# A change to a kernel

A Trainium2 kernel in raw Bass. Each change is traced through the code before it is run; then its result is given, and at the end why.

## The kernel

This version passes the check below. Parts that the changes do not touch are left out, as marked.

~~~python
from contextlib import ExitStack
import numpy as np
import concourse.bass as bass
import concourse.mybir as mybir
F32 = mybir.dt.float32
F32R = mybir.dt.float32r
ALU = mybir.AluOpType
ACT = mybir.ActivationFunctionType
AX = mybir.AxisListType
C, H, W = 64, 56, 56
HW = H * W
G, CPG = 8, 8
EPS = 1e-5
NCH = 7
NX = 4
CH = HW // NCH
EARLY = 8
NT = 25
HALF_KEYS = 24
PAIR = 2 * NT - 1
QC = 392
PIECES = ((0, 3), (3, 6), (6, 8))
NP = len(PIECES)
GROUPS = [range(a, b) for a, b in ((0, 4), (4, 8), (8, 12), (12, 16), (16, 19), (19, 22), (22, 25))]
LAST_GROUPS = GROUPS[:-1] + [range(22, 24), range(24, 25)]
BATCHES = [range(0, 7), range(7, 13), range(13, 19), range(19, 25)]
RING = 10
HALF = 1536
POOL_OF = (2, 2, 2, 2, 2, 1, 0)
POOLED = [t for g, (r, m) in enumerate(zip(GROUPS, POOL_OF)) for t in (r[:m] if g else r[1:1 + m])]
POOLED_IN = 5
LAT = 60
SHARE = 21
CENTRE_FIRST = (3, 4, 5, 0, 1, 2, 6, 7, 8)
SUM = -1
def base(n):
    return PAIR * (n // 2) + (NT - 1) * (n % 2)
def keys_of(n, t):
    return t if n % 2 == 0 else t - 1 if t else HALF_KEYS
def tiles_of(s):
    p, r = divmod(s, PAIR)
    return ([(2 * p, r)] if r < NT else []) + ([(2 * p + 1, r - NT + 1)] if r >= NT - 1 else [])
def groups(n, n_img):
    return LAST_GROUPS if n == n_img - 1 else GROUPS
def group_of(n, t, n_img):
    return next(g for g, r in enumerate(groups(n, n_img)) if t in r)
class Fill:
    def __init__(self, kind, n, i, j, first, last, n_img):
        self.kind, self.n, self.i, self.j, self.first, self.last = kind, n, i, j, first, last
        tiles = BATCHES[i] if kind == "g" else groups(n, n_img)[i]
        width = {"g": 1, "o": 2, "z": 4}[kind]
        tiles = [t for t in tiles if kind != "z" or t not in POOLED]
        if kind == "z" and i == POOLED_IN:
            tiles.append(SUM)
        self.units = [[(t, h) for h in range(width)] for t in tiles]
# ... lines 56 to 70 left out
    fills, ended, cleared = [], {}, {}
# ... lines 72 to 76 left out
    cur, at, mode = None, 0, 0
    cols = {"S": 128, "g": 128, "o": 64, "z": 32}
    def units_at(f, after):
        t, h = f.units[after][0]
        return end_add.get((f.n, POOLED[-1], f.j), inf) + LAT if t == SUM else 0.0
# ... lines 82 to 216 left out
def layer0(nc, ctx, memory, a, x, yd, hld, n_img):
    def sb(name, shape, dt=F32):
        return memory.enter_context(nc.sbuf_tensor("l0_" + name, shape, dt))
    def sem(name):
        return ctx.enter_context(nc.semaphore("l0_" + name))
    X2 = [sb(f"X2{i}", [128, HW]) for i in range(NX)]
    XH = [sb(f"XH{i}", [128, CH], F32R) for i in range(2)]
    XX = [sb(f"XX{i}", [128, CH], F32R) for i in range(4)]
    P2 = [sb(f"P2{i}", [128, 2, CH]) for i in range(3)]
    XB = [sb(f"XB{i}", [128, 4, CH]) for i in range(3)]
    U = [sb(f"U{i}", [128, 4, CH]) for i in range(3)]
    self_ = sb("self", [128, 3, 128])
    sel = sb("sel", [128, 3, 128], F32R)
    R = sb("R", [128, 32])
# ... lines 231 to 235 left out
    WT = sb("WT", [128, 2, 128])
# ... lines 237 to 240 left out
    YO = [sb(f"YO{i}", [128, HW]) for i in range(2)]
    TH = sb("TH", [128, HW // 4])
    HO = [sb(f"HO{i}", [128, HW // 4], F32R) for i in range(2)]
    LO = [sb(f"LO{i}", [128, HW // 4], F32R) for i in range(2)]
    SEL = memory.enter_context(nc.psum_tensor("l0_SEL", [128, 2, 2, 512], F32))
    TY = [memory.enter_context(nc.psum_tensor(f"l0_TY{i}", [128, 512], F32)) for i in range(4)]
    s_c = sem("c")
    s_ld = [sem(f"ld{i}") for i in range(NX)]
    s_st = [sem(f"st{i}") for i in range(2)]
    s_th = sem("th")
    s_hl = [sem(f"hl{i}") for i in range(2)]
    v_w = sem("vw")
    v_wt = sem("vwt")
    p_w = sem("pw")
    p_sel = sem("psel")
    p_t = sem("pt")
    p_y = sem("py")
    a_s = sem("as")
    g_m = sem("gm")
    g_x = sem("gx")
    g_h = sem("gh")
    v_t = sem("vt")
    NU = NCH * n_img
    def t_use(u, j):
        return 4 * u + j + max(0, u - 1)
    def y_use(u):
        return 4 * min(u + 2, NU) + u
    def cols(u):
        return slice((u % NCH) * CH, (u % NCH + 1) * CH)
    def stored(e):
        for n in range(max(0, n_img - 2), n_img):
            e.wait_ge(s_st[n % 2], 64 * (n // 2 + 1))
            e.wait_ge(s_hl[n % 2], 128 * (n // 2 + 1))
    def read(e):
        e.wait_ge(a_s, 3 * NU)
        e.wait_ge(v_t, y_use(NU - 1) + 1)
    def sync(e, early):
        def load(n):
            if n >= NX:
                e.wait_ge(g_x, NCH * (n - NX + 1))
            for b in range(4):
                c = 32 * (b // 2)
                e.dma_start(X2[n % NX][32 * b:32 * b + 32, :], x[n, c:c + 32]).then_inc(s_ld[n % NX], 16)
        def split_out(n):
            e.wait_ge(g_h, 2 * n + 2)
            for part, t in enumerate((HO[n % 2], LO[n % 2])):
                for j in range(4):
                    w = slice(HW // 4 * j, HW // 4 * (j + 1))
                    e.dma_start(hld[n, part, :, w], t[32 * j:32 * j + 32, :].bitcast(F32)).then_inc(s_hl[n % 2], 16)
        load(0)
        for k in range(2):
            e.dma_start(be3[64 * k:64 * k + 64, :, :].rearrange("p m c -> p (m c)"),
                        a["be3"][k].partition_broadcast(64)).then_inc(s_c, 16)
        for dst, src in ((W3[:, :, :], a["W3"]), (W2[:, :, :], a["W2"]), (self_[:, :, :], a["sel"]), (Mm[:, :], a["Mm"])):
            e.dma_start(dst, src).then_inc(s_c, 16)
        for n in range(1, min(NX, n_img)):
            load(n)
        for n in range(n_img):
            e.wait_ge(v_t, y_use(NCH * n + NCH - 1) + 1)
            if n >= 1:
                e.wait_ge(g_h, 2 * n)
            for j in range(4):
                w = slice(HW // 4 * j, HW // 4 * (j + 1))
                for m in range(2):
                    e.dma_start(TH[32 * j + 16 * m:32 * j + 16 * m + 16, :], YO[n % 2][32 * m:32 * m + 16, w])\
                     .then_inc(s_th, 16)
            for m in range(4):
                e.dma_start(yd[n, 16 * m:16 * m + 16], YO[n % 2][32 * m:32 * m + 16, :]).then_inc(s_st[n % 2], 16)
            if n + NX < n_img:
                load(n + NX)
            if n >= 1:
                split_out(n - 1)
            if n == min(EARLY, n_img - 1):
                for i in range(min(2, n_img - 1)):
                    e.wait_ge(s_st[i], 64)
                    e.wait_ge(s_hl[i], 128)
                early()
        split_out(n_img - 1)
        stored(e)
    def gpsimd(e):
        def masked(u):
            n = u // NCH
            if u % NCH == 0:
                e.wait_ge(s_ld[n % NX], 64 * (n // NX + 1))
            if u >= 2:
                e.wait_ge(g_x, u - 1)
            e.tensor_scalar(XH[u % 2][:, :], X2[n % NX][:, cols(u)], vec[:, 1:2], 0.0, ALU.mult, ALU.add)\
             .then_inc(g_m, 1)
        def parts(u):
            e.wait_ge(g_m, u + 1)
            if u >= 4:
                e.wait_ge(p_sel, 3 * (u - 3))
            e.tensor_tensor(XX[u % 4][:, :], X2[(u // NCH) % NX][:, cols(u)], XH[u % 2][:, :].bitcast(F32),
                            ALU.subtract).then_inc(g_x, 1)
        def split(n):
            e.wait_ge(s_th, 128 * (n + 1))
            if n >= 2:
                e.wait_ge(s_hl[n % 2], 128 * (n // 2))
            e.tensor_copy(HO[n % 2][:, :], TH[:, :]).then_inc(g_h, 1)
            e.wait_ge(g_h, 2 * n + 1)
            e.tensor_tensor(LO[n % 2][:, :], TH[:, :], HO[n % 2][:, :].bitcast(F32), ALU.subtract).then_inc(g_h, 1)
        e.wait_ge(s_c, 16 * 12)
        masked(0)
        for u in range(NU):
            if u + 1 < NU:
                masked(u + 1)
            parts(u)
            n, r = divmod(u - 12, NCH)
            if r == 0 and n >= 0:
                split(n)
        for n in range(max(0, (NU - 1 - 12) // NCH + 1), n_img):
            split(n)
    def scalar(e, roots):
        for dst, src in ((W1[:, :, :], a["W1"]), (vec[:, :], a["vec"]), (R[:, :], a["R"]), (bias[:, :], a["bias"])):
            e.dma_start(dst, src).then_inc(s_c, 16)
        for k in range(2):
            e.dma_start(be2[64 * k:64 * k + 64, :, :].rearrange("p m c -> p (m c)"),
                        a["be2"][k].partition_broadcast(64)).then_inc(s_c, 16)
        roots()
        for u in range(NU):
            e.wait_ge(p_sel, 3 * u + 1)
            if u >= 3:
                e.wait_ge(p_t, 2 * (u - 2))
            e.activation(P2[u % 3][:, :, :], SEL[:, (3 * u) % 2, :, 0:CH], ACT.Square, bias=vec[:, 0:1])\
             .then_inc(a_s, 1)
            for k in range(2):
                e.wait_ge(p_sel, 3 * u + 2 + k)
                if u >= 3 and k == 0:
                    e.wait_ge(v_t, t_use(u - 3, 3) + 1)
                e.activation(XB[u % 3][:, k::2, :], SEL[:, (3 * u + 1 + k) % 2, :, 0:CH], ACT.Copy).then_inc(a_s, 1)
    def vector(e):
        k = [0]
        def link(ins):
            ins.then_inc(v_w, 1)
            k[0] += 1
            e.wait_ge(v_w, k[0])
# ... lines 377 to 391 left out
        def outer(u, j):
            e.wait_ge(p_t, 2 * u + j // 2 + 1)
            e.wait_ge(a_s, 3 * u + 2 + j % 2)
            if u >= 3:
                e.wait_ge(p_y, u - 2)
            e.tensor_tensor(U[u % 3][:, j, :], TY[t_use(u, j) % 4][:, 0:CH], XB[u % 3][:, j, :], ALU.mult)\
             .then_inc(v_t, 1)
        def close(u):
            n = u // NCH
            e.wait_ge(p_y, u + 1)
            if u % NCH == 0 and n >= 2:
                e.wait_ge(s_st[n % 2], 64 * (n // 2))
                e.wait_ge(s_th, 128 * (n - 1))
            e.tensor_scalar(YO[n % 2][:, cols(u)], TY[y_use(u) % 4][:, 0:CH], bt[:, 0:1], None, ALU.add)\
             .then_inc(v_t, 1)
        for u in range(NU):
            for j in range(4):
                outer(u, j)
            if u >= 1:
                close(u - 1)
        close(NU - 1)
    def tensor(e):
        def select(u, s):
            i = 3 * u + s
            if s == 0:
                e.wait_ge(g_x, u + 1)
            if i >= 2:
                e.wait_ge(a_s, i - 1)
            for h in range(2):
                r = slice(64 * h, 64 * h + 64)
                ins = e.matmul(SEL[:, i % 2, h, 0:CH], sel[r, s, :], XX[u % 4][r, :], start=True, stop=True)
            ins.then_inc(p_sel, 1)
        def products(u, h):
            if h == 0:
                e.wait_ge(a_s, 3 * u + 1)
            k = t_use(u, 2 * h + 1)
            if k >= 4:
                e.wait_ge(v_t, k - 3)
            for j in range(2):
                r = slice(64 * j, 64 * j + 64)
                ins = e.matmul(TY[t_use(u, 2 * h + j) % 4][:, 0:CH], WT[r, h, :], P2[u % 3][r, h, :],
                               start=True, stop=True)
            ins.then_inc(p_t, 1)
        def sums(u):
            e.wait_ge(v_t, max(t_use(u, 3) + 1, y_use(u) - 3))
            for m in range(4):
                ins = e.matmul(TY[y_use(u) % 4][32 * m:32 * m + 32, 0:CH], R[:, :], U[u % 3][:, m, :],
                               start=True, stop=True)
            ins.then_inc(p_y, 1)
        e.wait_ge(v_wt, 1)
        e.matmul(TY[0][:, 0:256], Mm[:, :], W3[:, :, :].rearrange("p m c -> p (m c)"), start=True, stop=True)\
         .then_inc(p_w, 1)
        for s in range(3):
            select(0, s)
        e.wait_ge(v_wt, 2)
        for u in range(NU):
            ahead = u + 1 < NU
            if ahead:
                select(u + 1, 0)
            products(u, 0)
            if ahead:
                select(u + 1, 1)
            products(u, 1)
            if ahead:
                select(u + 1, 2)
            if u >= 1:
                sums(u - 1)
        sums(NU - 1)
    return sync, gpsimd, scalar, vector, tensor, stored, read
def build(nc, a, out, n_img):
    x = a["x"].rearrange("n c h w -> n c (h w)")
    out = out.rearrange("n c h w -> n c (h w)")
    yd = nc.dram_tensor("yd", (n_img, C, HW), F32, kind="Internal").ap()
    hld = nc.dram_tensor("hld", (n_img, 2, 32, HW), F32, kind="Internal").ap()
    pe_order, dve_order, pool_order, fills, ended, _ = plan(n_img)
    total = PAIR * n_img // 2
    index = {(f.kind, f.n, f.i, f.j): k for k, f in enumerate(fills)}
    ctx = ExitStack()
    with ctx:
        def sb(name, shape, dt=F32):
            return ctx.enter_context(nc.sbuf_tensor("at_" + name, shape, dt))
        def sem(name):
            return ctx.enter_context(nc.semaphore("at_" + name))
        THM = [sb(f"THM{i}", [128, HW], F32R) for i in range(2)]
        THS = sb("THS", [128, 2 * HALF], F32R)
        THL = sb("THL", [128, 2, 128], F32R)
        YT = [sb(f"YT{i}", [65, 896]) for i in range(2)]
        GT = [sb(f"GT{i}", [128, NT, C]) for i in range(2)]
        ZC = sb("ZC", [98, 32])
        MX = sb("MX", [128, 4, NP])
        NM = sb("NM", [128, 4])
        ZS = sb("ZS", [128, 4])
        RZ = sb("RZ", [128, 4])
        ones = sb("ones", [128, 3, 32])
        WG = sb("WG", [65, C])
        bn1 = sb("bn1", [65, 5, C])
        bn2 = sb("bn2", [128, 5])
        bq = sb("bq", [128, 5])
        w9 = sb("w9", [128, 9])
# ... lines 491 to 495 left out
        ACC = sb("ACC", [128, 4, QC])
        ZACC = sb("ZACC", [128, 2, QC])
        OUTB = sb("OUTB", [128, HW // 2])
        CIN = sb("CIN", [128, 30, 58])
        ZB = sb("ZB", [128, 30, 56])
        ZP = sb("ZP", [128, HW])
        last = n_img - 1
        OUTL = GT[1 - last % 2][:, :, :].rearrange("p t c -> p (t c)")[:, 0:HW // 2]
        CINL = ZP[:, 0:30 * 58].rearrange("p (r w) -> p r w", w=58)
        spread = THL[:, :, :].bitcast(F32).rearrange("p i (k c) -> p (i k) c", c=64)
        PS = ctx.enter_context(nc.psum_tensor("at_S", [128, 2, 3, 512], F32))
        AV = [ctx.enter_context(nc.psum_tensor(f"at_AV{i}", [128, 512], F32)) for i in range(2)]
        att = nc.dram_tensor("att", (2, C, HW), F32, kind="Internal").ap()
        zd = nc.dram_tensor("zd", (2, HW), F32, kind="Internal").ap()
        rzd = nc.dram_tensor("rzd", (2, HW), F32, kind="Internal").ap()
        s_c = sem("c")
        s_thm = [sem(f"thm{i}") for i in range(2)]
        s_ths = [sem(f"ths{i}") for i in range(2)]
        s_thl = sem("thl")
        s_yt = [sem(f"yt{i}") for i in range(2)]
# ... lines 516 to 518 left out
        s_ep = sem("ep")
        s_out = sem("out")
        g_ms = sem("gms")
        g_w = sem("gw")
        g_done = sem("gdone")
        g_cl = sem("gcl")
        g_fin = sem("gfin")
        s_ol = sem("ol")
        s_halo = sem("halo")
        v_rl = sem("vrl")
        v_ol = sem("vol")
        v_sc = sem("vsc")
        v_bd = sem("vbd")
        pe_b = sem("peb")
        g_add = sem("gadd")
        a_sq = sem("asq")
        v_w = sem("vw")
        v_wt = sem("vwt")
        v_ms = sem("vms")
        v_nm = sem("vnm")
        v_fin = sem("vfin")
        v_m = sem("vm")
        v_r = sem("vr")
        v_ev = sem("vev")
        v_rc = sem("vrc")
        pe_s = sem("pes")
# ... lines 545 to 548 left out
        def added(n, t, h):
            return 2 * (len(POOLED) * n + POOLED.index(t)) + h + 1
        def ready_at(n):
            return ended[index["o" if n == last else "z", n, len(groups(n, n_img)) - 1, 3 if n == last else 1]]
        def yt_of(k):
            if k in (2, 3):
                return THM[1][0:65, 896 * (k - 2):896 * (k - 1)].bitcast(F32)
            return YT[k % 2][:, :]
        @block.sync
        def _(e):
            def thm(n):
                if n >= 2:
                    e.wait_ge(pe_s, NP * (base(n - 2) + NT))
                elif n == 1:
                    e.wait_ge(pe_f, index["g", 0, 3, 0] + 1)
                for blk in range(4):
                    e.dma_start(THM[n % 2][32 * blk:32 * blk + 32, :].bitcast(F32), hld[n, blk % 2]).then_inc(s_thm[n % 2], 16)
            def ths(n, h):
                lo, hi = (0, HALF) if h == 0 else (HALF, 2 * HALF)
                if n >= 1:
                    e.wait_ge(pe_s, NP * (base(n - 1) + (n - 1) % 2 + (12 if h == 0 else 24)))
                for blk in range(4):
                    e.dma_start(THS[32 * blk:32 * blk + 32, lo:hi].bitcast(F32), hld[n, blk // 2, :, lo:hi])\
                     .then_inc(s_ths[h], 16)
            def thl(n):
                if n >= 2:
                    e.wait_ge(pe_s, NP * (PAIR * (n // 2 - 1) + NT))
                i = n % 2
                for blk in range(4):
                    e.dma_start(THL[32 * blk:32 * blk + 32, i, 64 * i:64 * i + 64].bitcast(F32),
                                hld[n, blk // 2, :, 2 * HALF:]).then_inc(s_thl, 16)
            def yt(n, b):
                k = 4 * n + b
                if k >= 4:
                    k_ = k - 2 if k >= 6 else k - 4
                    e.wait_ge(pe_f, index["g", k_ // 4, k_ % 4, 0] + 1)
                r = BATCHES[b]
                lo, hi = 128 * r[0], min(128 * (r[-1] + 1), HW)
                e.dma_start(yt_of(k)[0:64, 0:hi - lo], yd[n, :, lo:hi]).then_inc(s_yt[k % 2], 16)
            def acc_out(n, kind, i):
                e.wait_ge(v_ev, index[kind, n, len(GROUPS) - 1, i] + 1)
                if kind == "o":
                    for h in range(2):
                        q = 4 * h + i
                        e.dma_start(att[n % 2, :, QC * q:QC * q + QC], ACC[64 * h:64 * h + 64, i, :])\
                         .then_inc(s_acc, 16)
                else:
                    for j in range(4):
                        q = 4 * i + j
                        e.dma_start(zd[n % 2, QC * q:QC * q + QC].rearrange("(o q) -> o q", o=1),
                                    ZACC[32 * j:32 * j + 1, i, :]).then_inc(s_acc, 16)
            def z_in(n):
                e.wait_ge(s_acc, 256 * (n + 1))
                e.dma_start(ZC[:, :], zd[n % 2].rearrange("(p f) -> p f", f=32)).then_inc(s_zc, 16)
            def z_out(n):
                if n == 0:
                    e.wait_ge(g_ms, 9)
                else:
                    e.wait_ge(g_done, n)
                    e.wait_ge(s_out, 32 * n)
                halves = [(slice(64 * h, 64 * h + 64), *((0, 29, 1) if h == 0 else (27, 56, 0)), h) for h in range(2)]
                for p, r0, r1, d0, h in halves:
                    e.dma_start(CIN[p, d0:d0 + 29, 1:57],
                                att[n % 2, :, W * r0:W * r1].rearrange("c (r w) -> c r w", w=W)).then_inc(s_ep, 16)
                    e.dma_start(OUTB[p, :], yd[n, :, HW // 2 * h:HW // 2 * (h + 1)]).then_inc(s_ep, 16)
                e.wait_ge(v_rc, n + 1)
                e.dma_start(rzd[n % 2].rearrange("(p f) -> p f", f=32), ZC[:, :]).then_inc(s_rz, 16)
                e.wait_ge(s_rz, 16 * (n + 1))
                for p, r0, r1, d0, h in halves:
                    e.dma_start(ZB[p, d0:d0 + 29, :].rearrange("p r w -> p (r w)"),
                                rzd[n % 2, W * r0:W * r1].partition_broadcast(64)).then_inc(s_ep, 16)
            def store(n):
                e.wait_ge(g_done, n + 1)
                for h in range(2):
                    e.dma_start(out[n, :, HW // 2 * h:HW // 2 * (h + 1)], OUTB[64 * h:64 * h + 64, :])\
                     .then_inc(s_out, 16)
            def last_in():
                if last:
                    e.wait_ge(pe_f, index["o", last - 1, len(GROUPS) - 1, 3] + 1)
                for h in range(2):
                    e.dma_start(OUTL[64 * h:64 * h + 64, :], yd[last, :, HW // 2 * h:HW // 2 * (h + 1)]).then_inc(s_ol, 16)
            def last_out():
                e.wait_ge(v_bd, 3)
                e.wait_ge(v_sc, 2)
                e.dma_start(CINL[64:128, 0, 1:57], CINL[0:64, 28, 1:57]).then_inc(s_halo, 16)
                e.dma_start(CINL[0:64, 29, 1:57], CINL[64:128, 1, 1:57]).then_inc(s_halo, 16)
                for done, r0, r1 in ((v_fin, 0, SHARE), (g_fin, SHARE, 28)):
                    e.wait_ge(done, 1)
                    for h in range(2):
                        e.dma_start(out[last, :, HW // 2 * h + W * r0:HW // 2 * h + W * r1],
                                    OUTL[64 * h:64 * h + 64, W * r0:W * r1]).then_inc(s_out, 16)
            todo = []
            for n in range(n_img):
                f = base(n)
                if n >= 1:
                    todo.append((f - NT + 1.2, thm, (n,)))
                    todo.append((f - NT + 14, ths, (n, 0)))
                    todo.append((f + 1.1, ths, (n, 1)))
                    for b in range(4):
                        todo.append((ended[index["g", n, b, 0]] - 5 + 0.01 * b, yt, (n, b)))
                if n >= 2:
                    todo.append((f - NT + 15, thl, (n,)))
                r = ready_at(n)
                if n == last:
                    todo.append((r + 15, last_out, ()))
                    continue
                for kind, m in (("o", 4), ("z", 2)):
                    for i in range(m):
                        todo.append((ended[index[kind, n, len(GROUPS) - 1, i]] + 1, acc_out, (n, kind, i)))
                todo.append((r + 1.5, z_in, (n,)))
                todo.append((r + 4, z_out, (n,)))
                todo.append((ready_at(n + 1) + 3.9 if n + 1 < last else r + 24, store, (n,)))
                if n + 1 == last:
                    todo.append((r + 8, last_in, ()))
            def early():
                e.wait_ge(g_ms, 7)
                thm(0)
                for h in range(2):
                    ths(0, h)
                for n in range(min(2, n_img)):
                    thl(n)
                e.wait_ge(v_ms, 3)
                for b in range(4):
                    yt(0, b)
            l0_sync(e, early)
            for _, f, args in sorted(todo, key=lambda v: v[0]):
                f(*args)
            e.wait_ge(s_out, 32 * n_img + 32)
        @block.gpsimd
        def _(e):
            e.memset(ones[:, 0, :], 1.0).then_inc(g_ms, 1)
            e.memset(ones[:, 1:3, :], 0.0).then_inc(g_ms, 1)
            e.wait_ge(g_ms, 2)
            for i in range(2):
                used, rest = (slice(64 * i, 64 * i + 64), slice(64 - 64 * i, 128 - 64 * i))
                e.memset(ones[used, 1 + i, :], 1.0).then_inc(g_ms, 1)
                e.memset(GT[i][rest, HALF_KEYS, :], 0.0).then_inc(g_ms, 1)
                e.wait_ge(g_ms, 4 + 2 * i)
            e.memset(THL[:, :, :].bitcast(F32), 0.0).then_inc(g_ms, 1)
            l0_gpsimd(e)
            l0_stored(e)
            e.memset(CIN[:, :, :], 0.0).then_inc(g_ms, 1)
            e.memset(ZB[:, :, :], 0.0).then_inc(g_ms, 1)
            k = [0]
            def link(ins):
                ins.then_inc(g_w, 1)
                k[0] += 1
                e.wait_ge(g_w, k[0])
            O3 = OUTB[:, :].rearrange("p (r w) -> p r w", w=W)
            T3 = ZB[:, 1:29, :]
            def add(n, t, h):
                s = base(n) + t
                v = ring[:, s % RING, HW // 2 * h:HW // 2 * (h + 1)]
                z = ZP[:, HW // 2 * h:HW // 2 * (h + 1)]
                e.wait_ge(a_p2, s + 1)
                if n == last and t == POOLED[0] and h == 0:
                    if n:
                        e.wait_ge(pe_s, NP * (base(n - 1) + NT))
                    e.memset(spread[:, :, :], 0.0).then_inc(g_cl, 1)
                    e.wait_ge(g_cl, 1)
                    for j in range(4):
                        e.memset(spread[32 * j:32 * j + 1, j, :], 1.0).then_inc(g_cl, 1)
                        e.wait_ge(g_cl, 2 + j)
                if t == POOLED[0]:
                    if n:
                        e.wait_ge(pe_f, index["z", n - 1, POOLED_IN, h] + 1)
                    e.tensor_copy(z, v).then_inc(g_add, 1)
                else:
                    e.wait_ge(g_add, added(n, t, h) - 2)
                    e.tensor_tensor(z, z, v, ALU.add).then_inc(g_add, 1)
            def convolve(n, step):
                v, part = divmod(step - 2, 2)
                i, j = divmod(v, 3)
                if step == 0:
                    e.wait_ge(s_ep, 96 * (n + 1))
                    link(e.tensor_tensor(CIN[:, :, 1:57], CIN[:, :, 1:57], ZB[:, :, :], ALU.mult))
                elif step == 1:
                    link(e.tensor_scalar(OUTB[:, :], OUTB[:, :], 1.0, bq[:, 4:5], ALU.mult, ALU.add))
                elif part == 0:
                    link(e.tensor_scalar(T3, CIN[:, i:i + 28, j:j + 56], w9[:, v:v + 1], 0.0, ALU.mult, ALU.add))
                elif v < 8:
                    link(e.tensor_tensor(O3, O3, T3, ALU.add))
                else:
                    e.tensor_tensor(O3, O3, T3, ALU.add).then_inc(g_done, 1)
            def last_rows():
                O3 = OUTL.rearrange("p (r w) -> p r w", w=W)[:, SHARE:28, :]
                T3 = ZB[:, 0:28 - SHARE, :]
                if last:
                    e.wait_ge(g_done, last)
                e.wait_ge(v_ol, 1)
                e.wait_ge(v_bd, 3)
                e.wait_ge(v_sc, 4)
                for k_, v in enumerate(CENTRE_FIRST):
                    i, j = divmod(v, 3)
                    if k_ == 3:
                        e.wait_ge(s_halo, 32)
                    link(e.tensor_scalar(T3, CINL[:, SHARE + i:28 + i, j:j + 56], w9[:, v:v + 1], 0.0, ALU.mult, ALU.add))
                    ins = e.tensor_tensor(O3, O3, T3, ALU.add)
                    if k_ < 8:
                        link(ins)
                ins.then_inc(g_fin, 1)
            e.wait_ge(v_wt, 1)
            for what, n, i in pool_order:
                if what == "add":
                    add(*n, i)
                else:
                    convolve(n, i)
            last_rows()
        @block.scalar
        def _(e):
            for dst, src in ((bn1[:, 0:4, :].rearrange("p a c -> p (a c)"), a["bn1"].partition_broadcast(65)),
                             (bn1[0:64, 4, :], a["wg"]), (bn2[:, 0:4], a["bn2"]), (w9[:, :], a["w9"])):
                e.dma_start(dst, src).then_inc(s_c, 16)
            def roots():
                e.wait_ge(v_w, 2)
                e.activation(bn1[:, 3, :], bn1[:, 3, :], ACT.Sqrt).then_inc(a_sq, 1)
                e.activation(bn2[:, 3:4], bn2[:, 3:4], ACT.Sqrt).then_inc(a_sq, 1)
            l0_scalar(e, roots)
            def first(s):
                i = s % 4
                e.wait_ge(v_nm, s + 1)
                if s >= 4:
                    e.wait_ge(v_r, s - 3)
                v = ring[:, s % RING, :]
                e.activation(v, v, ACT.Exp, bias=NM[:, i:i + 1], accum_out=ZS[:, i:i + 1]).then_inc(a_p1, 1)
            def second(s):
                i = s % 4
                e.wait_ge(v_r, s + 1)
                v = ring[:, s % RING, :]
                e.activation(v, v, ACT.Exp, scale=RZ[:, i:i + 1]).then_inc(a_p2, 1)
            for s in range(total + 1):
                if s < total:
                    first(s)
                if s >= 1:
                    second(s - 1)
        @block.vector
        def _(e):
            k = [0]
            def link(ins):
                ins.then_inc(v_w, 1)
                k[0] += 1
                e.wait_ge(v_w, k[0])
            for i in range(2):
                e.memset(YT[i][64:65, :], 1.0).then_inc(v_ms, 1)
            e.memset(THM[1][64:65, 0:2 * 896].bitcast(F32), 1.0).then_inc(v_ms, 1)
            e.wait_ge(s_c, 16 * 4)
            link(e.tensor_scalar(bn1[:, 3, :], bn1[:, 3, :], EPS, None, ALU.add))
            link(e.tensor_scalar(bn2[:, 3:4], bn2[:, 3:4], EPS, None, ALU.add))
            e.wait_ge(a_sq, 2)
            link(e.reciprocal(bn1[:, 3, :], bn1[:, 3, :]))
            link(e.tensor_tensor(bn1[:, 0, :], bn1[:, 0, :], bn1[:, 3, :], ALU.mult))
            link(e.tensor_tensor(bn1[:, 2, :], bn1[:, 2, :], bn1[:, 0, :], ALU.mult))
            link(e.tensor_tensor(WG[0:64, :], bn1[0:64, 4, :], bn1[0:64, 0, :], ALU.mult))
            link(e.tensor_tensor(WG[64:65, :], bn1[64:65, 1, :], bn1[64:65, 2, :], ALU.subtract))
            link(e.reciprocal(bq[:, 0:1], bn2[:, 3:4]))
            link(e.tensor_tensor(bq[:, 1:2], bn2[:, 0:1], bq[:, 0:1], ALU.mult))
            link(e.tensor_tensor(bq[:, 2:3], bn2[:, 2:3], bq[:, 1:2], ALU.mult))
            link(e.tensor_tensor(bq[:, 4:5], bn2[:, 1:2], bq[:, 2:3], ALU.subtract))
            e.tensor_scalar(w9[:, :], w9[:, :], bq[:, 1:2], float(W) / float(H), ALU.mult, ALU.mult)\
             .then_inc(v_wt, 1)
            l0_vector(e)
            def piece(k):
# ... lines 811 to 814 left out
                if s >= RING and c == 0:
                    for m, u in tiles_of(s - RING):
                        e.wait_ge(pe_f, index["z", m, group_of(m, u, n_img), 1] + 1)
                        if u in POOLED:
                            e.wait_ge(g_add, added(m, u, 1))
# ... lines 820 to 824 left out
            def negmax(s):
                i = s % 4
                e.wait_ge(v_m, NP * (s + 1))
                if s >= 4:
                    e.wait_ge(a_p1, s - 3)
                e.tensor_reduce(NM[:, i:i + 1], MX[:, i, :], axis=AX.X, op=ALU.max, negate=True)\
                 .then_inc(v_nm, 1)
            def recip(s):
                i = s % 4
                e.wait_ge(a_p1, s + 1)
                if s >= 4:
                    e.wait_ge(a_p2, s - 3)
                e.reciprocal(RZ[:, i:i + 1], ZS[:, i:i + 1]).then_inc(v_r, 1)
            def shares(n):
                e.wait_ge(s_zc, 16 * (n + 1))
                e.reciprocal(ZC[:, :], ZC[:, :]).then_inc(v_rc, 1)
            def last_recip(i):
                e.wait_ge(v_ev, index["z", last, len(groups(last, n_img)) - 1, i] + 1)
                e.reciprocal(ZACC[:, i, :], ZACC[:, i, :]).then_inc(v_rl, 1)
            def last_rows():
                O3 = OUTL.rearrange("p (r w) -> p r w", w=W)[:, 0:SHARE, :]
                e.wait_ge(s_ol, 32)
                e.wait_ge(pe_f, index["z", last, POOLED_IN, 1] + 1)
                e.tensor_scalar(OUTL, OUTL, bq[:, 4:5], None, ALU.add).then_inc(v_ol, 1)
                for r in (CINL[:, 0, :], CINL[:, 29, :], CINL[:, 1:29, 0:58:57]):
                    e.memset(r, 0.0).then_inc(v_bd, 1)
                for k_ in (0, 3, 1, 2):
                    e.wait_ge(pe_b, k_ + 1)
                    if k_ == 0:
                        e.wait_ge(v_ev, len(fills))
                    e.tensor_tensor(CINL[:, 1 + 7 * k_:8 + 7 * k_, 1:57], ACC[:, k_, :].rearrange("p (r w) -> p r w", w=W),
                                    PS[:, k_ // 3, k_ % 3, 0:QC].rearrange("p (r w) -> p r w", w=W), ALU.mult)\
                     .then_inc(v_sc, 1)
                e.wait_ge(v_bd, 3)
                e.wait_ge(v_sc, 4)
                e.wait_ge(v_ol, 1)
                for k_, v in enumerate(CENTRE_FIRST):
                    i, j = divmod(v, 3)
                    if k_ == 3:
                        e.wait_ge(s_halo, 32)
                    ins = e.scalar_tensor_tensor(out=O3, in0=CINL[:, i:i + SHARE, j:j + 56], scalar=w9[:, v:v + 1],
                                                 in1=O3, op0=ALU.mult, op1=ALU.add)
                    if k_ < 8:
                        link(ins)
                ins.then_inc(v_fin, 1)
            def evacuate(f):
                fl, src = fills[f], AV[f % 2]
                e.wait_ge(pe_f, f + 1)
                if fl.kind == "g":
                    r = BATCHES[fl.i]
                    full = [t for t in r if t != HALF_KEYS]
                    h = 64 * (fl.n % 2)
                    spans = [(slice(0, 128), full[0], len(full))] + [(slice(h, h + 64), HALF_KEYS, 1)] * (HALF_KEYS in r)
                    for p, t0, m in spans:
                        o = t0 - r[0]
                        v = src[p, 64 * o:64 * (o + m)].rearrange("p (t c) -> p t c", c=64)
                        ins = e.tensor_scalar(GT[fl.n % 2][p, t0:t0 + m, :], v, 0.0, 6.0, ALU.max, ALU.min)
                elif fl.kind == "o":
                    v = ACC[:, fl.j, :]
                    if fl.i == 0:
                        if fl.n >= 1:
                            e.wait_ge(s_acc, 256 * fl.n)
                        else:
                            l0_stored(e)
                        ins = e.tensor_copy(v, src[:, 0:QC])
                    else:
                        ins = e.tensor_tensor(v, src[:, 0:QC], v, ALU.add)
                else:
                    v = ZACC[:, fl.j, :]
                    if fl.i == 0:
                        if fl.n >= 1:
                            e.wait_ge(s_acc, 256 * fl.n)
                        else:
                            l0_stored(e)
                        ins = e.tensor_copy(v, src[:, 0:QC])
                    else:
                        ins = e.tensor_tensor(v, src[:, 0:QC], v, ALU.add)
                ins.then_inc(v_ev, 1)
            acts = {"M": piece, "nm": negmax, "r": recip, "ev": evacuate}
            for n in range(last):
                late = dve_order.index(("ev", index["z", n, len(GROUPS) - 1, 1])) + 14
                dve_order.insert(late, ("rc", n))
            for i in range(2):
                end = dve_order.index(("ev", index["z", last, len(groups(last, n_img)) - 1, i])) + 1
                dve_order.insert(end, ("rl", i))
            acts["rc"] = shares
            acts["rl"] = last_recip
            for what, *args in dve_order:
                acts[what](*args)
            last_rows()
        @block.tensor
        def _(e):
            def scores(k):
                s, c = divmod(k, NP)
                of = tiles_of(s)
                for n, t in of:
                    if t == 0 and c == 0:
                        e.wait_ge(s_thm[n % 2], 64 * (n // 2 + 1))
                    if keys_of(n, t) in (0, 12) and c == 0:
                        e.wait_ge(s_ths[keys_of(n, t) // 12], 64 * (n + 1))
                if len(of) == 2 and c == 0:
                    e.wait_ge(s_thl, 128 * (of[0][0] // 2 + 1))
                if k >= 2:
                    e.wait_ge(v_m, k - 1)
                a_, b = PIECES[c]
                for j in range(a_, b):
                    for i, (n, t) in enumerate(of):
                        q = 128 * keys_of(n, t)
                        own = THS[:, q:q + 128] if len(of) == 1 else THL[:, i, :]
                        ins = e.matmul(PS[:, k % 2, j - a_, 0:QC], own, THM[n % 2][:, QC * j:QC * j + QC],
                                       start=(i == 0), stop=(i == len(of) - 1))
                ins.then_inc(pe_s, 1)
            def unit(f, i):
# ... lines 938 to 942 left out
                if i == 0:
                    if f >= 2:
                        e.wait_ge(v_ev, f - 1)
                    if fl.kind == "g":
                        if fl.n == 0 and fl.i == 0:
# ... lines 948 to 950 left out
                    else:
                        e.wait_ge(a_p2, base(fl.n) + groups(fl.n, n_img)[fl.i][-1] + 1)
                        e.wait_ge(v_ev, index["g", fl.n, 3, 0] + 1)
                slot = (base(fl.n) + t) % RING
                part = 0 if t == SUM or keys_of(fl.n, t) != HALF_KEYS else 1 + fl.n % 2
                for _, j in fl.units[i]:
# ... lines 957 to 966 left out
                    else:
                        q = QC * (4 * fl.j + j)
                        v = ZP[:, q:q + QC] if t == SUM else ring[:, slot, q:q + QC]
                        ins = e.matmul(dst[32 * j:32 * j + 32, 0:QC], ones[:, part, :], v,
                                       start=(i == 0), stop=(i == len(fl.units) - 1))
                if i == len(fl.units) - 1:
                    ins.then_inc(pe_f, 1)
            l0_tensor(e)
            l0_read(e)
            e.wait_ge(g_ms, 7)
            e.wait_ge(v_ms, 3)
            for what, f, i in pe_order:
                if what == "S":
                    scores(f)
                else:
                    unit(f, i)
            e.wait_ge(g_cl, 5)
            e.wait_ge(v_m, NP * total)
            e.wait_ge(v_rl, 2)
            for k in range(4):
                for h in range(2):
# ... lines 988 to 992 left out
    one = len(pairs) + 8
# ... lines 994 to 1025 left out
def lay_out(inputs):
# ... lines 1027 to 1042 left out
    def rows(v):
        return np.repeat(v, 8).reshape(2, 2, 128).transpose(1, 0, 2).reshape(2, 256)
    def gapped(v):
        return np.concatenate([np.asarray(v).reshape(4, 16), np.zeros((4, 16), f)], 1).reshape(128)
# ... lines 1047 to 1050 left out
    bn2 = np.stack([np.tile(vec[k], 2) for k in ("gamma2", "beta2", "mean2", "var2")], 1)
    w9 = np.asarray(inputs["L1_conv_w_dw"]).reshape(C, 9)
# ... lines 1053 to 1060 left out
def program(nc, arrays):
    a = {}
    for name, v in arrays.items():
        a[name] = nc.dram_tensor(f"in_{name}", v.shape, mybir.dt.from_np(v.dtype), kind="ExternalInput").ap()
    n_img = arrays["x"].shape[0]
    out = nc.dram_tensor("out_0", (n_img, C, H, W), F32, kind="ExternalOutput").ap()
    build(nc, a, out, n_img)
def kernel(**inputs):
    import concourse.bacc as bacc
    from concourse.bass_utils import run_bass_kernel_spmd
    arrays = {k: np.ascontiguousarray(v) for k, v in lay_out(inputs).items()}
    nc = bacc.Bacc("TRN2", target_bir_lowering=False, num_devices=1, dynamic_dma_scratch_size=1024)
    program(nc, arrays)
    r = run_bass_kernel_spmd(nc, [{f"in_{k}": v for k, v in arrays.items()}], core_ids=[0])
    return r.results[0]["out_0"]
~~~

## The check

Each version is built for the chip and then run in the instruction-level simulator with its race detector on. The run must end, and the outputs must be finite and agree with the reference within bounds. A version can fail by a data race, a semaphore race, a deadlock, NaN or inf, wrong values, a read of memory that it has not written, or a refusal by the build. The simulator fills memory that was never written with NaN and refuses most reads of bytes that still belong to an earlier tile.

## Change 1, to the kernel above

~~~diff
--- before.py
+++ after.py
@@ -15,6 +15,7 @@
 NX = 4
 CH = HW // NCH
 EARLY = 8
+SPLIT_AT = 14
 NT = 25
 HALF_KEYS = 24
 PAIR = 2 * NT - 1
@@ -30,7 +31,6 @@
 POOLED = [t for g, (r, m) in enumerate(zip(GROUPS, POOL_OF)) for t in (r[:m] if g else r[1:1 + m])]
 POOLED_IN = 5
 LAT = 60
-SHARE = 21
 CENTRE_FIRST = (3, 4, 5, 0, 1, 2, 6, 7, 8)
 SUM = -1
 def base(n):
@@ -245,6 +245,7 @@
     SEL = memory.enter_context(nc.psum_tensor("l0_SEL", [128, 2, 2, 512], F32))
     TY = [memory.enter_context(nc.psum_tensor(f"l0_TY{i}", [128, 512], F32)) for i in range(4)]
     s_c = sem("c")
+    s_l0 = sem("lfirst")
     s_ld = [sem(f"ld{i}") for i in range(NX)]
     s_st = [sem(f"st{i}") for i in range(2)]
     s_th = sem("th")
@@ -262,9 +263,9 @@
     v_t = sem("vt")
     NU = NCH * n_img
     def t_use(u, j):
-        return 4 * u + j + max(0, u - 1)
+        return 4 * u + j + 2 * max(0, (u - 1) // 2)
     def y_use(u):
-        return 4 * min(u + 2, NU) + u
+        return 4 * min(u - u % 2 + 3, NU) + u
     def cols(u):
         return slice((u % NCH) * CH, (u % NCH + 1) * CH)
     def stored(e):
@@ -278,22 +279,25 @@
         def load(n):
             if n >= NX:
                 e.wait_ge(g_x, NCH * (n - NX + 1))
+            w = slice(0 if n else CH, HW)
             for b in range(4):
                 c = 32 * (b // 2)
-                e.dma_start(X2[n % NX][32 * b:32 * b + 32, :], x[n, c:c + 32]).then_inc(s_ld[n % NX], 16)
+                e.dma_start(X2[n % NX][32 * b:32 * b + 32, w], x[n, c:c + 32, w]).then_inc(s_ld[n % NX], 16)
         def split_out(n):
             e.wait_ge(g_h, 2 * n + 2)
             for part, t in enumerate((HO[n % 2], LO[n % 2])):
                 for j in range(4):
                     w = slice(HW // 4 * j, HW // 4 * (j + 1))
                     e.dma_start(hld[n, part, :, w], t[32 * j:32 * j + 32, :].bitcast(F32)).then_inc(s_hl[n % 2], 16)
-        load(0)
+        for b in range(4):
+            c = 32 * (b // 2)
+            e.dma_start(X2[0][32 * b:32 * b + 32, 0:CH], x[0, c:c + 32, 0:CH]).then_inc(s_l0, 16)
         for k in range(2):
             e.dma_start(be3[64 * k:64 * k + 64, :, :].rearrange("p m c -> p (m c)"),
                         a["be3"][k].partition_broadcast(64)).then_inc(s_c, 16)
         for dst, src in ((W3[:, :, :], a["W3"]), (W2[:, :, :], a["W2"]), (self_[:, :, :], a["sel"]), (Mm[:, :], a["Mm"])):
             e.dma_start(dst, src).then_inc(s_c, 16)
-        for n in range(1, min(NX, n_img)):
+        for n in range(min(NX, n_img)):
             load(n)
         for n in range(n_img):
             e.wait_ge(v_t, y_use(NCH * n + NCH - 1) + 1)
@@ -310,17 +314,19 @@
                 load(n + NX)
             if n >= 1:
                 split_out(n - 1)
-            if n == min(EARLY, n_img - 1):
-                for i in range(min(2, n_img - 1)):
+            if EARLY <= n < EARLY + 2 * len(early) and (n - EARLY) % 2 == 0:
+                for i in range(2):
                     e.wait_ge(s_st[i], 64)
                     e.wait_ge(s_hl[i], 128)
-                early()
+                early[(n - EARLY) // 2]()
         split_out(n_img - 1)
         stored(e)
     def gpsimd(e):
         def masked(u):
             n = u // NCH
-            if u % NCH == 0:
+            if u == 0:
+                e.wait_ge(s_l0, 64)
+            elif u % NCH == (n == 0):
                 e.wait_ge(s_ld[n % NX], 64 * (n // NX + 1))
             if u >= 2:
                 e.wait_ge(g_x, u - 1)
@@ -345,10 +351,10 @@
             if u + 1 < NU:
                 masked(u + 1)
             parts(u)
-            n, r = divmod(u - 12, NCH)
+            n, r = divmod(u - SPLIT_AT, NCH)
             if r == 0 and n >= 0:
                 split(n)
-        for n in range(max(0, (NU - 1 - 12) // NCH + 1), n_img):
+        for n in range(max(0, (NU - 1 - SPLIT_AT) // NCH + 1), n_img):
             split(n)
     def scalar(e, roots):
         for dst, src in ((W1[:, :, :], a["W1"]), (vec[:, :], a["vec"]), (R[:, :], a["R"]), (bias[:, :], a["bias"])):
@@ -407,8 +413,10 @@
         for u in range(NU):
             for j in range(4):
                 outer(u, j)
-            if u >= 1:
+            if u >= 2 and u % 2 == 0:
+                close(u - 2)
                 close(u - 1)
+        close(NU - 2)
         close(NU - 1)
     def tensor(e):
         def select(u, s):
@@ -454,8 +462,10 @@
             products(u, 1)
             if ahead:
                 select(u + 1, 2)
-            if u >= 1:
+            if u >= 2 and u % 2 == 0:
+                sums(u - 2)
                 sums(u - 1)
+        sums(NU - 2)
         sums(NU - 1)
     return sync, gpsimd, scalar, vector, tensor, stored, read
 def build(nc, a, out, n_img):
@@ -522,19 +532,18 @@
         g_w = sem("gw")
         g_done = sem("gdone")
         g_cl = sem("gcl")
-        g_fin = sem("gfin")
+        g_yt = sem("gyt")
         s_ol = sem("ol")
         s_halo = sem("halo")
-        v_rl = sem("vrl")
         v_ol = sem("vol")
         v_sc = sem("vsc")
+        v_rl = sem("vrl")
         v_bd = sem("vbd")
         pe_b = sem("peb")
         g_add = sem("gadd")
         a_sq = sem("asq")
         v_w = sem("vw")
         v_wt = sem("vwt")
-        v_ms = sem("vms")
         v_nm = sem("vnm")
         v_fin = sem("vfin")
         v_m = sem("vm")
@@ -632,11 +641,12 @@
                 e.wait_ge(v_sc, 2)
                 e.dma_start(CINL[64:128, 0, 1:57], CINL[0:64, 28, 1:57]).then_inc(s_halo, 16)
                 e.dma_start(CINL[0:64, 29, 1:57], CINL[64:128, 1, 1:57]).then_inc(s_halo, 16)
-                for done, r0, r1 in ((v_fin, 0, SHARE), (g_fin, SHARE, 28)):
-                    e.wait_ge(done, 1)
+                for part in range(2):
+                    e.wait_ge(v_fin, part + 1)
                     for h in range(2):
-                        e.dma_start(out[last, :, HW // 2 * h + W * r0:HW // 2 * h + W * r1],
-                                    OUTL[64 * h:64 * h + 64, W * r0:W * r1]).then_inc(s_out, 16)
+                        lo = HW // 4 * part
+                        e.dma_start(out[last, :, HW // 2 * h + lo:HW // 2 * h + lo + HW // 4],
+                                    OUTL[64 * h:64 * h + 64, lo:lo + HW // 4]).then_inc(s_out, 16)
             todo = []
             for n in range(n_img):
                 f = base(n)
@@ -660,16 +670,19 @@
                 todo.append((ready_at(n + 1) + 3.9 if n + 1 < last else r + 24, store, (n,)))
                 if n + 1 == last:
                     todo.append((r + 8, last_in, ()))
-            def early():
+            def first_keys(h):
+                for blk in range(2 * h, 2 * h + 2):
+                    e.dma_start(THM[0][32 * blk:32 * blk + 32, :].bitcast(F32), hld[0, blk % 2]).then_inc(s_thm[0], 16)
+            def shared_keys():
                 e.wait_ge(g_ms, 7)
-                thm(0)
-                for h in range(2):
-                    ths(0, h)
-                for n in range(min(2, n_img)):
+                for n in range(2):
                     thl(n)
-                e.wait_ge(v_ms, 3)
-                for b in range(4):
+            def first_y(h):
+                e.wait_ge(g_yt, 3)
+                for b in range(2 * h, 2 * h + 2):
                     yt(0, b)
+            early = [lambda: first_keys(0), lambda: first_keys(1), lambda: ths(0, 0), lambda: ths(0, 1),
+                     shared_keys, lambda: first_y(0), lambda: first_y(1)]
             l0_sync(e, early)
             for _, f, args in sorted(todo, key=lambda v: v[0]):
                 f(*args)
@@ -685,6 +698,12 @@
                 e.memset(GT[i][rest, HALF_KEYS, :], 0.0).then_inc(g_ms, 1)
                 e.wait_ge(g_ms, 4 + 2 * i)
             e.memset(THL[:, :, :].bitcast(F32), 0.0).then_inc(g_ms, 1)
+            e.wait_ge(g_ms, 7)
+            for i in range(2):
+                e.memset(YT[i][64:65, :], 1.0).then_inc(g_yt, 1)
+                e.wait_ge(g_yt, i + 1)
+            e.memset(THM[1][64:65, 0:2 * 896].bitcast(F32), 1.0).then_inc(g_yt, 1)
+            e.wait_ge(g_yt, 3)
             l0_gpsimd(e)
             l0_stored(e)
             e.memset(CIN[:, :, :], 0.0).then_inc(g_ms, 1)
@@ -730,30 +749,12 @@
                     link(e.tensor_tensor(O3, O3, T3, ALU.add))
                 else:
                     e.tensor_tensor(O3, O3, T3, ALU.add).then_inc(g_done, 1)
-            def last_rows():
-                O3 = OUTL.rearrange("p (r w) -> p r w", w=W)[:, SHARE:28, :]
-                T3 = ZB[:, 0:28 - SHARE, :]
-                if last:
-                    e.wait_ge(g_done, last)
-                e.wait_ge(v_ol, 1)
-                e.wait_ge(v_bd, 3)
-                e.wait_ge(v_sc, 4)
-                for k_, v in enumerate(CENTRE_FIRST):
-                    i, j = divmod(v, 3)
-                    if k_ == 3:
-                        e.wait_ge(s_halo, 32)
-                    link(e.tensor_scalar(T3, CINL[:, SHARE + i:28 + i, j:j + 56], w9[:, v:v + 1], 0.0, ALU.mult, ALU.add))
-                    ins = e.tensor_tensor(O3, O3, T3, ALU.add)
-                    if k_ < 8:
-                        link(ins)
-                ins.then_inc(g_fin, 1)
             e.wait_ge(v_wt, 1)
             for what, n, i in pool_order:
                 if what == "add":
                     add(*n, i)
                 else:
                     convolve(n, i)
-            last_rows()
         @block.scalar
         def _(e):
             for dst, src in ((bn1[:, 0:4, :].rearrange("p a c -> p (a c)"), a["bn1"].partition_broadcast(65)),
@@ -788,9 +789,6 @@
                 ins.then_inc(v_w, 1)
                 k[0] += 1
                 e.wait_ge(v_w, k[0])
-            for i in range(2):
-                e.memset(YT[i][64:65, :], 1.0).then_inc(v_ms, 1)
-            e.memset(THM[1][64:65, 0:2 * 896].bitcast(F32), 1.0).then_inc(v_ms, 1)
             e.wait_ge(s_c, 16 * 4)
             link(e.tensor_scalar(bn1[:, 3, :], bn1[:, 3, :], EPS, None, ALU.add))
             link(e.tensor_scalar(bn2[:, 3:4], bn2[:, 3:4], EPS, None, ALU.add))
@@ -841,32 +839,34 @@
             def last_recip(i):
                 e.wait_ge(v_ev, index["z", last, len(groups(last, n_img)) - 1, i] + 1)
                 e.reciprocal(ZACC[:, i, :], ZACC[:, i, :]).then_inc(v_rl, 1)
-            def last_rows():
-                O3 = OUTL.rearrange("p (r w) -> p r w", w=W)[:, 0:SHARE, :]
+            def last_prepare():
                 e.wait_ge(s_ol, 32)
+                e.tensor_scalar(OUTL, OUTL, bq[:, 4:5], None, ALU.add).then_inc(v_ol, 1)
                 e.wait_ge(pe_f, index["z", last, POOLED_IN, 1] + 1)
-                e.tensor_scalar(OUTL, OUTL, bq[:, 4:5], None, ALU.add).then_inc(v_ol, 1)
                 for r in (CINL[:, 0, :], CINL[:, 29, :], CINL[:, 1:29, 0:58:57]):
                     e.memset(r, 0.0).then_inc(v_bd, 1)
+            def last_rows():
+                e.wait_ge(v_ev, len(fills))
                 for k_ in (0, 3, 1, 2):
                     e.wait_ge(pe_b, k_ + 1)
-                    if k_ == 0:
-                        e.wait_ge(v_ev, len(fills))
                     e.tensor_tensor(CINL[:, 1 + 7 * k_:8 + 7 * k_, 1:57], ACC[:, k_, :].rearrange("p (r w) -> p r w", w=W),
                                     PS[:, k_ // 3, k_ % 3, 0:QC].rearrange("p (r w) -> p r w", w=W), ALU.mult)\
                      .then_inc(v_sc, 1)
                 e.wait_ge(v_bd, 3)
                 e.wait_ge(v_sc, 4)
                 e.wait_ge(v_ol, 1)
-                for k_, v in enumerate(CENTRE_FIRST):
-                    i, j = divmod(v, 3)
-                    if k_ == 3:
-                        e.wait_ge(s_halo, 32)
-                    ins = e.scalar_tensor_tensor(out=O3, in0=CINL[:, i:i + SHARE, j:j + 56], scalar=w9[:, v:v + 1],
-                                                 in1=O3, op0=ALU.mult, op1=ALU.add)
-                    if k_ < 8:
-                        link(ins)
-                ins.then_inc(v_fin, 1)
+                for part in range(2):
+                    r = 14 * part
+                    O3 = OUTL.rearrange("p (r w) -> p r w", w=W)[:, r:r + 14, :]
+                    for k_, v in enumerate(CENTRE_FIRST):
+                        i, j = divmod(v, 3)
+                        if k_ == 3:
+                            e.wait_ge(s_halo, 32)
+                        ins = e.scalar_tensor_tensor(out=O3, in0=CINL[:, r + i:r + i + 14, j:j + 56], scalar=w9[:, v:v + 1],
+                                                     in1=O3, op0=ALU.mult, op1=ALU.add)
+                        if k_ < 8:
+                            link(ins)
+                    ins.then_inc(v_fin, 1)
             def evacuate(f):
                 fl, src = fills[f], AV[f % 2]
                 e.wait_ge(pe_f, f + 1)
@@ -904,10 +904,12 @@
             for n in range(last):
                 late = dve_order.index(("ev", index["z", n, len(GROUPS) - 1, 1])) + 14
                 dve_order.insert(late, ("rc", n))
-            for i in range(2):
-                end = dve_order.index(("ev", index["z", last, len(groups(last, n_img)) - 1, i])) + 1
-                dve_order.insert(end, ("rl", i))
+            dve_order.insert(dve_order.index(("ev", index["z", last, len(groups(last, n_img)) - 1, 0])), ("lp",))
             acts["rc"] = shares
+            acts["lp"] = last_prepare
+            g = len(groups(last, n_img)) - 1
+            dve_order.insert(dve_order.index(("ev", index["z", last, g, 1])) + 1, ("rl", 0))
+            dve_order.insert(dve_order.index(("ev", index["o", last, g, 1])) + 1, ("rl", 1))
             acts["rl"] = last_recip
             for what, *args in dve_order:
                 acts[what](*args)
@@ -974,7 +976,7 @@
             l0_tensor(e)
             l0_read(e)
             e.wait_ge(g_ms, 7)
-            e.wait_ge(v_ms, 3)
+            e.wait_ge(g_yt, 3)
             for what, f, i in pe_order:
                 if what == "S":
                     scores(f)
~~~

### Trace

1. Hunks in order.
- `SPLIT_AT = 14` added, `SHARE` removed.
- New semaphore `s_l0`; `t_use`, `y_use` renumbered (`TY` banks, `v_t`).
- `load(0)` split: `X2[0]` columns `0:CH` on `s_l0`, the rest on `s_ld[0]`.
- `early` becomes seven pieces at n = 8, 10, ..., 20.
- `masked` waits; `split` moved to u = 7n+14.
- `close` and `sums` run in pairs.
- `g_fin`, `v_ms` removed, `g_yt` added.
- `last_out` stores two halves on `v_fin`.
- `first_keys`, `shared_keys`, `first_y` (`THM[0]`, `THS`, `THL`, `YT`).
- Memsets of partition 64 move to GpSimd; the GpSimd `last_rows` goes.
- Vector `last_prepare`, two-part `last_rows`, `lp` and `rl` positions; the PE waits `g_yt`.

2. Do the counts match the vector order? The order of `v_t` uses is outer(0) 0-3, outer(1) 4-7, outer(2) 8-11, close(0) 12, close(1) 13, outer(3) 14-17, outer(4) 18-21, close(2) 22, close(3) 23. The formulas give `t_use(0,0)`=0, `t_use(2,0)`=8, `t_use(3,0)`=14, `t_use(4,0)`=18, `y_use(0)`=12, `y_use(1)`=13, `y_use(2)`=22, `y_use(3)`=23. `total = PAIR * n_img // 2` pairs the images, so n_img and NU are even. Then NU-2 closes precede outer(NU-1), `y_use(NU-2)`=5NU-2, and `read` waits 5NU, which is the full count.

3. Is a `TY` bank written before its reader has finished? Use k writes bank k%4 and needs use k-4 done.
- `products(3,0)`: k=15, waits `v_t`>=12, writes banks 2 and 3, last read by uses 10 and 11.
- `products(3,1)`: k=17, waits 14, writes banks 0 and 1 after close(0) and close(1).
- `sums(0)` waits max(4, 9)=9 for bank 0 (use 8); `sums(1)` waits 10 for bank 1 (use 9).
- The two row tiles of `products` take consecutive uses and so different banks.

4. Does the pairing make a cycle? `sums(2)` in PE trip 4 needs `v_t`>=19, that is outer(4,0). That op waits `p_t`>=9 (`products(4,0)`, earlier in the trip) and `p_y`>=2 (`sums(1)`, trip 2). outer(5) waits `p_y`>=3, given in trip 4. `U[u % 3]` stays protected, since outer(u+3) waits `p_y`>=u+1. The scalar wait `t_use(u - 3, 3) + 1` follows the new numbering and lies three chunks back. Every edge points backwards.

5. First load. Four DMAs give `s_l0`=64, awaited at u=0. For n=0 the test `u % NCH == (n == 0)` holds at u=1, which waits `s_ld[0]`>=64 for columns 448:3136. For n=4, u=28 waits 128. `parts(0)` reads columns 0:448 behind `g_m`>=1. The two writes to `X2[0]` touch disjoint columns, and `load(4)` waits `g_x`>=7.

6. Can the later `split` block the sync queue? Sync trip n waits close(7n+6) and `g_h`>=2n, the latter from split(n-1) at u=7n+7. That split needs `s_th`>=128n from trip n-1 and `s_hl` from `split_out(n-3)` in trip n-2. close(7n+6) runs at vector trip 7n+7 or 7n+8; the PE needs `parts(7n+9)` at most, which follows split(n-1) and not split(n). close(7n) waits `s_th`>=128(n-1) from trip n-2. Taking 32 images as an example, NU=224: the loop splits up to n=29 and the tail starts at 209//7+1=30, so each image is split once.

7. Early pieces. They run only if n reaches 20, so n_img must be at least 21; with fewer, `s_ths`, `s_thl` or `s_yt` would never be met. The image count comes from `lay_out` and the inputs, which are not printed. Each piece waits `s_st[i]`>=64 and `s_hl[i]`>=128. Image 2's store is issued behind close(14), which waited `s_st[0]`>=64, and its `split_out` behind split(2), which waited `s_hl[0]`>=128; these values therefore name images 0 and 1 only. `first_keys(0)` and `first_keys(1)` give `s_thm[0]`=64, as `scores` expects. `thl(0)` and `thl(1)` give 128 behind `g_ms`>=7.

8. Moved memsets. They write SBUF from partition 64, which GpSimd can reach, each followed by its own `g_yt` wait. `yt` writes partitions 0:64 only. The PE reads partition 64 after `e.wait_ge(g_yt, 3)`. Both users of `v_ms` were replaced. Two semaphores come and two go.

9. Removed GpSimd `last_rows`. Its waits were `g_done`>=last (for the `ZB` scratch), `v_ol`, `v_bd`, `v_sc` and `s_halo`. Vector does not use `ZB` and keeps the other four. `store(last-1)` still waits `g_done` itself.

10. `last_prepare`. `OUTL` is loaded by `last_in` and read behind `s_ol`>=32. Before `last_in` the sync queue runs `z_out(last-1)`, which needs `v_rc`>=last; that `rc` sits 14 entries after image last-1's final z evacuation, well ahead of group 7 of the last image. The memsets write `CINL`, which is `ZP[:, 0:1740]`, after `pe_f` passes fill ("z", last, 5, 1), the PE's read of `ZP`. This wait now precedes the evacuation of ("z", last, 7, 0). It is met when group 5's fill comes earlier than group 7's; the fill order is built in lines left out.

11. `rl` positions. ("rl", 0) follows the evacuation of z(7,1) and waits for z(7,0). ("rl", 1) follows o(7,1) and waits `v_ev` for z(7,1), an increment from the same engine. It would hang if o(7,1) came first. `ready_at` takes o(·,3) as the final fill of the last image and z(·,1) for the others, which points to z before o there; the exact order is not printed. The PE waits `v_rl`>=2 only after all its units, so no evacuation depends on it.

12. Vector `last_rows`. `v_ev`>=len(fills) covers `ACC`. The products write rows 1-28, columns 1:57, apart from the memset borders. `last_out` waits `v_bd`>=3 and `v_sc`>=2 (k_=0 and 3, rows 1-7 and 22-28) before the halo copies. Part 0 reads rows 0-15; row 0 is read at i=0, after `s_halo`>=32. Part 1 reads rows 15-28 for the centre taps and row 29 at i=2, also after it. Eight taps are linked and the ninth raises `v_fin`. The unlinked step into part 1 changes to other `OUTL` rows. Each part is 14×56=784=HW/4 columns, matching `lo`. `s_out` totals 32(n_img-1)+64, equal to the final wait.

13. Weighing. No printed line yields a race, a miscount or an unwritten read. The riskiest new access is the memset of `CINL` over `ZP` moved into `last_prepare`, closed by `e.wait_ge(pe_f, index["z", last, POOLED_IN, 1] + 1)`. What remains is a possible hang, from an image count under 21 or from an unprinted fill order in steps 10 and 11; neither follows from the printed code. The forecast is a pass.

Verdict before the run: it passes the check (chance of passing: 80 in 100).

### Result

The version passed the check. It also gave the right result on a Trainium2 chip.

## Why change 1 passed

A near version failed with a data race:

~~~text
RaceCondition: Serialization hazard (Pool instruction with Q7 core 4 writing SBUF partitions 64-79 then Pool instruction with Q7 core 0 writing SBUF partitions 64-79): the earlier instruction is Pool instruction #11 and engine Pool is only synchronized with Pool instructions through #10 when the current instruction issues; two Q7 cores both reading, or both writing, the same 16 SBUF partitions at the same time can corrupt data and hang the Pool engine (seen on trn2 hardware). Make the Pool engine wait for the earlier instruction's completion before it issues the current one.
Earlier instruction:
[cut]
~~~

From that version to this one:

~~~diff
--- before.py
+++ after.py
@@ -699,7 +699,10 @@
                 e.wait_ge(g_ms, 4 + 2 * i)
             e.memset(THL[:, :, :].bitcast(F32), 0.0).then_inc(g_ms, 1)
+            e.wait_ge(g_ms, 7)
             for i in range(2):
                 e.memset(YT[i][64:65, :], 1.0).then_inc(g_yt, 1)
+                e.wait_ge(g_yt, i + 1)
             e.memset(THM[1][64:65, 0:2 * 896].bitcast(F32), 1.0).then_inc(g_yt, 1)
+            e.wait_ge(g_yt, 3)
             l0_gpsimd(e)
             l0_stored(e)
~~~

The weakest place was the three memsets moved from the vector queue to GpSimd. `YT[i][64:65, :]` and `THM[1][64:65, 0:2 * 896]` all lie in partition 64, directly behind the 128-partition memset of `THL`. The bytes are disjoint, but the message states a rule on partitions: two Q7 cores writing the same 16 partitions at once can corrupt data and hang the engine. It names core 4 then core 0 on partitions 64-79, the earlier instruction being #11 and Pool synchronized only through #10 when the current one issues: likely the `THL` memset followed by the first `YT` memset. `e.wait_ge(g_ms, 7)` closes that pair; the waits on `g_yt` order the following instructions in the same way (which of them the detector needs was not run singly).

The Trainium skill, GPSIMD Engine Reference, says consecutive Pool instructions are no barrier between cores.

In the earlier kernel these memsets ran on the vector engine, and the memsets on `used` and `rest` already had `e.wait_ge(g_ms, 4 + 2 * i)` behind them.

The trace in hindsight. The forecast was right. Step 8 touched the real risk but only half closed it: it noted "each followed by its own `g_yt` wait" without asking what precedes the first memset, never quoted the GpSimd `e.wait_ge(g_ms, 7)` behind the `THL` memset, and gave no rule for why the waits are needed. The recounts of `t_use`, `y_use`, the banks, the split tail and `s_out` in steps 2, 3, 6 and 12 hold. Step 13 ranked the `CINL` memset over `ZP` as the riskiest new access; the near version shows the GpSimd memsets were the place that could fail. No step misstates the code. Steps 7, 10 and 11 rested on left-out lines (image count, fill order), and step 6 used 32 images as an example; the finished run settles that these cause no hang at the tested size.

To carry over. When memsets or copies move onto GpSimd, check each one against the GpSimd instruction before and after it: where both write the same block of 16 partitions over different partition ranges, look for a completion wait between them even if the tensors differ.
